# A change to a kernel

A Trainium2 kernel in Tile for eight cores. Each change is traced through the code before it is run; then its result is given, and at the end why.

## The inputs

From the reference program:

~~~python
kernel_name = 'mk_audio_tower_d1_tok_audfeat512_r4_ef332b'
~~~

The reference program's inputs, by name, type and shape, before any split over the cores:

~~~text
x: bfloat16 [8, 375, 23]
L0_tok_W: bfloat16 [128, 115]
L0_tok_b: bfloat16 [128]
L0_attn_ln_g: bfloat16 [128]
L0_attn_ln_b: bfloat16 [128]
L0_attn_w_qkv: bfloat16 [128, 1536]
L0_attn_w_out: bfloat16 [512, 128]
L0_attn_b_out: bfloat16 [128]
L0_attn_w_res: bfloat16 [8, 1, 33, 1]
L0_ffn_positions: bfloat16 [128, 128]
L0_ffn_scales: bfloat16 [128]
L0_ffn_value_weight: bfloat16 [128, 128, 128]
L0_ffn_out_W: bfloat16 [128, 128]
L0_ffn_out_b: bfloat16 [128]
~~~

## The kernel

This version passes the check below. Parts that the changes do not touch are left out, as marked.

~~~python
import ml_dtypes
import numpy as np
import concourse.bass as bass
from concourse import mybir
from concourse.kernels.custom_comms.operand import get_peer_info
from concourse.libnrt import ArmIdentity
F = mybir.dt.float32
B = mybir.dt.bfloat16
H = mybir.dt.float16
ACT = mybir.ActivationFunctionType
ALU = mybir.AluOpType
AX = mybir.AxisListType
PAD = 13
N = 384
NTOK = 2968.0
EPS = 1e-5
HALVES = (slice(0, 64), slice(64, 128))
def input_shard_spec():
    return {"x": (("core_a", "core_b", "hbm"), None, None)}
def kernel(tc, ins, outs):
    nc = tc.nc
    out = outs[0]
    GROUP = [list(range(8))]
    PA = {ArmIdentity(k, n=128).logical: ArmIdentity(k, n=128).pa for k in range(128)}
    v, s, g, pe, sp = nc.vector, nc.scalar, nc.gpsimd, nc.tensor, nc.sync
# ... lines 26 to 41 left out
    sdram = nc.inline_tensor(sn, name="stab")
    def mm(o, l, r, start=True, stop=True, **k):
        return pe.matmul(o, l, r, start=start, stop=stop, **k)
    def quad(o, l, r, pairs, start=True, stop=True):
        for j, p in enumerate(pairs):
            for sl in HALVES:
                mm(o[sl, j, :], l(sl, p), r(sl, p), start=start, stop=stop, skip_group_check=True)
    ENG = mybir.EngineType
    with (
        nc.allow_low_precision(reason="fp32 inside, rounded once on output"),
        tc.manual_schedule(engines={ENG.SP, ENG.PE, ENG.DVE, ENG.Activation, ENG.Pool}),
        tc.sbuf_pool(name="cst", bufs=1) as cp,
        tc.sbuf_pool(name="wk", bufs=3) as wp,
        tc.sbuf_pool(name="pk", bufs=4) as kp,
        tc.sbuf_pool(name="yk", bufs=6) as yp,
        tc.psum_pool(name="psa", bufs=3) as pa,
        tc.psum_pool(name="psb", bufs=3) as pb,
        tc.psum_pool(name="psc", bufs=1) as pc,
        tc.tile_pool(name="dr", bufs=1, space=bass.MemoryType.DRAM) as dp,
    ):
        cnt = [0]
        def T(shape, dt, name):
            return cp.tile(shape, dt, name=name)
        def ps(name, shape=(128, 512), dt=F, tag="w"):
            cnt[0] += 1
            pool = {"w": pa, "y": pb, "z": pc, "j": pc}[tag]
            return pool.tile(list(shape), dt, name=f"{name}_{cnt[0]}", tag=tag)
        s.preload_act_table_set("natural_log_exp_and_others")
        xw = T([128, 3, 115], B, "xw")
        xin = ins["x"]
        sp.dma_start(out=xw[PAD:128, 0, :], in_=bass.AP(xin, 0, [[23, 115], [1, 115]]))
        sp.dma_start(out=xw[:, 1:3, :], in_=bass.AP(xin, 115 * 23, [[23, 128], [128 * 23, 2], [1, 115]]))
        tokW = T([128, 115], B, "tokW")
        s.dma_start(out=tokW[:], in_=ins["L0_tok_W"][:])
        cols = T([128, 3], B, "cols")
        s.dma_start(out=cols[:, 0:1], in_=ins["L0_tok_b"][:].unsqueeze(1))
        wqkv = T([128, 1536], B, "wqkv")
        sp.dma_start(out=wqkv[:], in_=ins["L0_attn_w_qkv"][:])
        pos = T([128, 128], B, "pos")
        sp.dma_start(out=pos[:], in_=ins["L0_ffn_positions"][:])
        oW = T([128, 128], B, "oW")
        sp.dma_start(out=oW[:], in_=ins["L0_ffn_out_W"][:])
        sel2 = T([32, 3], F, "sel2")
        sp.dma_start(out=sel2[:], in_=sdram[:])
        ct = T([128, 258], B, "ct")
        sp.dma_start(out=ct[:], in_=cdram[:])
        colg = T([128, 2], B, "colg")
        sp.dma_start(out=colg[:, 0:1], in_=ins["L0_attn_ln_g"][:].unsqueeze(1))
        sp.dma_start(out=colg[:, 1:2], in_=ins["L0_attn_ln_b"][:].unsqueeze(1))
        wres = T([8, 33], B, "wres")
        sp.dma_start(out=wres[:], in_=ins["L0_attn_w_res"][:].rearrange("h a k b -> h (a k b)"))
# ... lines 93 to 96 left out
        ident = T([128, 128], B, "ident")
# ... lines 98 to 105 left out
        idf = T([128, 128], F, "idf")
# ... lines 107 to 110 left out
        for sl in HALVES:
# ... lines 112 to 120 left out
        epsc = T([128, 3], F, "epsc")
# ... lines 122 to 124 left out
        mone = T([128, 1], F, "mone")
# ... lines 126 to 128 left out
        V = T([128, 8, 16, 128], B, "V")
        gat = T([128, 3, 8, 128], B, "gat")
        blk = T([8, 8, 64], B, "blk")
        g.affine_select(
            blk[:], onesb[0:8, 0:64].unsqueeze(1).to_broadcast([8, 8, 64]), [[-1, 8], [0, 64]], ALU.is_equal, 0.0,
            base=0, channel_multiplier=1,
        )
        sel = T([128, 24, 16, 8], B, "sel")
        selv = sel[:].rearrange("p a i j -> p a (i j)")
        idx = ident[:].rearrange("p (j d) -> p d j", d=16)
        idn = ident[:].rearrange("p (i g) -> p g i", g=8)
        cen = T([128, 128], B, "cen")
        g.tensor_scalar(cen[:], ident[:], -1.0 / 128, None, ALU.add)
        for i in range(13):
            g.tensor_copy(sel[:, 0:16, i, :], idx)
        jk = [None]
        def warm(n):
            for _ in range(n):
                if jk[0] is None:
                    jk[0] = ps("junk", tag="j")
                mm(jk[0][:, 0:128], wsrc[:, 0:128], wsrc[:, 0:128], skip_group_check=True)
        warm(28)
        HF = 192
        pT = ps("pT", (128, 512), B)
        pe.transpose(pT[0:115, 0:128], xw[:, 0, :], ident[:])
        pe.transpose(pT[0:115, 384:512], tokW[:], ident[:])
        for t in (1, 2):
            pe.transpose(pT[0:115, t * 128 : (t + 1) * 128], xw[:, t, :], ident[:])
        wxT = T([115, 512], B, "wxT")
        v.tensor_copy(wxT[:], pT[0:115, :])
# ... lines 159 to 195 left out
        mm(psm[:], arow[:], sel2[:])
        mkq = T([128, 4, 2, 128], B, "mkq")
        mqk = T([128, 4, 2, 128], B, "mqk")
        pwm = []
        for a, b in ((4, 0), (0, 4)):
            for q, sl in enumerate(HALVES):
                pw = ps("pw", (128, 4, 128), tag="y") if len(pwm) < 3 else ps("pw", (128, 4, 128), tag="z")
                for p in range(4):
                    mm(pw[:, p, :], wT[sl, a + p, :], wT[sl, b + p, :])
                pwm.append(pw)
        bn = T([128, 5], F, "bn")
        v.tensor_copy(bn[:, 3:4], psm[:, 0:1])
        v.tensor_scalar(bn[:, 0:1], psm[:, 0:1], psm[:, 1:2], EPS, ALU.mult, ALU.add)
        s.activation(bn[:, 1:2], psm[:, 2:3], ACT.Ln, bias=bn[:, 0:1])
        s.activation(bn[:, 2:3], bn[:, 1:2], ACT.Exp, scale=-0.5)
        for dst, q, pw in ((mkq, 0, pwm[0]), (mkq, 1, pwm[1])):
            s.copy(dst[:, :, q, :], pw[:])
        warm(16)
        hn = T([128, N], H, "hn")
        pht = [ps("pht", (128, 128), H) for t in range(3)]
        for t in range(3):
            v.tensor_scalar(
                hn[:, t * 128 : (t + 1) * 128], hr[:, t * 128 : (t + 1) * 128], bn[:, 3:4], bn[:, 2:3],
                ALU.subtract, ALU.mult,
            )
            pe.transpose(pht[t][:], hn[:, t * 128 : (t + 1) * 128], idh[:])
        wout = T([128, 4, 128], B, "wout")
        g.tensor_copy(wout[0:1, 0, 0:1], arow[0:1, 0:1])
        gf = T([128, 3], F, "gf")
        g.tensor_copy(gf[:, 0:2], colg[:])
# ... lines 226 to 228 left out
        sp.dma_start(out=wout[:], in_=ins["L0_attn_w_out"][:].rearrange("(a p) c -> p a c", p=128))
        wzd = dp.tile([8, 287], B, name="wzd")
        toep = T([128, 8, 160], B, "toep")
        g.tensor_copy(wz[:, 127:160], wres[:, ::-1])
        sp.dma_start(out=wzd[:], in_=wz[:])
        wzt = wzd[:]
        rows = T([128, 3, 128], B, "rows")
        sp.dma_start(out=rows[:, 0, :], in_=ins["L0_attn_b_out"][:].partition_broadcast(128))
        sp.dma_start(out=rows[:, 1, :], in_=ins["L0_ffn_scales"][:].partition_broadcast(128))
        sp.dma_start(out=rows[:, 2, :], in_=ins["L0_ffn_out_b"][:].partition_broadcast(128))
        sp.dma_start(out=toep[:], in_=bass.AP(wzt.tensor, wzt.offset, [[1, 128], [287, 8], [1, 160]]))
# ... lines 240 to 247 left out
        def lns(t):
            v.bn_stats(st6[:, t, :], pht[t][:])
        def lna(t):
            v.bn_aggr(mv[:, t, :], st6[:, t, :])
            s.activation(lw[:, t : t + 1], mv[:, t, 1:2], ACT.Ln, bias=epsc[:, 1:2], scale=1.0 + EPS)
            s.activation(lw[:, 3 + t : 4 + t], lw[:, t : t + 1], ACT.Exp, scale=-0.5)
        def lnx(t):
            v.tensor_scalar(xn[:, t, :], pht[t][:], mv[:, t, 0:1], lw[:, 3 + t : 4 + t], ALU.subtract, ALU.mult)
        lns(0), lna(0), lns(1), lna(1), lnx(0), lns(2), lna(2), lnx(1), lnx(2)
        s.copy(mqk[:, :, 0, :], pwm[2][:])
        s.copy(mqk[:, :, 1, :], pwm[3][:])
        posT = T([128, 128], B, "posT")
        pos0 = T([128, 128], B, "pos0")
        posq = T([128, 128], B, "posq")
        posb = T([128, 128], F, "posb")
        oWT = T([128, 128], B, "oWT")
        pf_ = ps("pT3", (128, 256), B, tag="y")
        pe.transpose(pf_[:, 0:128], pos[:], ident[:])
        pe.transpose(pf_[:, 128:256], oW[:], ident[:])
        warm(20)
        pxl = ps("pxl", (128, 64), tag="z")
        for t in range(3):
            mm(pxl[:], xn[:, t, :], ct[:, t * 64 : (t + 1) * 64], start=t == 0, stop=t == 2)
        xl = T([128, 64], B, "xl")
        v.scalar_tensor_tensor(xl[:], pxl[:], gf[:, 2:3], cntb[:], ALU.mult, ALU.add)
        hs = T([128, 3, 128], F, "hs")
        for t in range(3):
            s.copy(hs[:, t, :], pht[t][:])
        s.activation(lw[:, 6:9], mv[:, :, 1], ACT.Ln, bias=epsc[:, 0:1])
        s.activation(lw[:, 9:12], lw[:, 6:9], ACT.Exp, scale=-0.5)
        s.copy(pos0[:], pf_[:, 0:128])
        s.copy(oWT[:], pf_[:, 128:256])
        hx = T([128, 3, 128], F, "hx")
        def hx_t(t):
            g.tensor_scalar(hx[:, t, :], hs[:, t, :], mv[:, t, 0:1], lw[:, 9 + t : 10 + t], ALU.subtract, ALU.mult)
        hx_t(0)
        pxT = ps("pxT", (128, N), B)
# ... lines 285 to 299 left out
        for q, sl in enumerate(HALVES):
# ... lines 301 to 318 left out
        U = T([128, 4, 128], H, "U")
# ... lines 320 to 323 left out
        a1 = T([128, 4, N], B, "a1")
        resT = T([128, 4, N], B, "resT")
        P_ = {}
        def tl(t):
            return slice(t * 128, (t + 1) * 128)
        def pv_mm(t):
            P_["v", t] = ps("pv", tag="j" if t == 1 else "w")
            mm(P_["v", t][:], xnR[:, tl(t)], wqkv[:, 1024:1536])
        def pv_ev(t):
            s.copy(vt[:, t, :], P_["v", t][:])
        def p3_mm(p):
            P_["3", p] = ps("p3", (128, N))
            mm(P_["3", p][:], hm[:, tl(p)], xnR[:])
        def p3_mx(p):
            v.tensor_reduce(m3[:, p : p + 1], P_["3", p][:], axis=AX.X, op=ALU.max, negate=True)
        def p3_ex(p):
            s.activation(
                e3r[:, p, :], P_["3", p][:], ACT.Exp, bias=m3[:, p : p + 1], accum_out=m3[:, 4 + p : 5 + p]
            )
        def e3_T(t):
            P_["e3", t] = ps("p3t", (128, 512), B)
            for p in range(4):
                pe.transpose(P_["e3", t][:, tl(p)], e3r[:, p, tl(t)], ident[:])
        def e3_ev(t, e):
            (s.copy if e else v.tensor_copy)(e3[:, t, :], P_["e3", t][:])
        def w3_mm(ps_):
            if "w3" not in P_:
                P_["w3"] = ps("pw3", (128, 4, 64))
            for p in ps_:
                for t in range(3):
                    for q, sl in enumerate(HALVES):
                        c0 = p * 128 + q * 64
                        mm(P_["w3"][sl, p, :], vt[:, t, c0 : c0 + 64], e3[:, t, c0 : c0 + 64], start=t == 0,
                           stop=t == 2, skip_group_check=True)
        def u_mm():
            P_["u"] = ps("pu0", (128, 4, 128))
            quad(P_["u"], lambda sl, p: w3[sl, p, :], lambda sl, p: wout[sl, p, :], range(4))
        def u_ev():
            v.tensor_tensor(U[:], P_["u"][:], r3[:].unsqueeze(2).to_broadcast([128, 4, 128]), op=ALU.mult)
        def p1_mm(t):
            P_["1", t] = ps("p1")
            mm(P_["1", t][:], xnT[:, tl(t)], gm[:], stop=False, skip_group_check=True)
        def p1_mx(t):
            v.tensor_reduce(
                m1[:, t, :], P_["1", t][:].rearrange("p (a b) -> p a b", a=8), axis=AX.X, op=ALU.max, negate=True
            )
        def p1_T(ts_):
            jk[0] = None
            P_["m"] = ps("pm", (8, 256), tag="j")
            for k, t in enumerate(ts_):
                mm(P_["m"][:, k * 128 : (k + 1) * 128], m1[:, t, :], ident[:])
        def p1_Te(ts_):
            v.tensor_copy(
                m1T[:, ts_[0] : ts_[-1] + 1, :].rearrange("p a b -> p (a b)"), P_["m"][:, 0 : len(ts_) * 128]
            )
        def p1_sub(t):
            mm(P_["1", t][:], m1T[:, t, :], blk[:].rearrange("p a b -> p (a b)"), start=False, skip_group_check=True)
        def e1_ex(t):
            s.activation(e1[:, t, :], P_["1", t][:], ACT.Exp)
            e1_sum(t)
        def e1_sum(t):
            src_ = e1[:, t, :].rearrange("p (a b) -> p a b", a=8)
            w_ = 32
            while w_:
                g.tensor_tensor(sq1[:, t, :, 0:w_], src_[:, :, 0:w_], src_[:, :, w_ : 2 * w_], op=ALU.add)
                src_ = sq1[:, t]
                w_ //= 2
        def e1_rec(t):
            e1v = e1[:, t, :].rearrange("p (a b) -> p a b", a=8)
            v.reciprocal(sq1[:, t, :, 1:2], sq1[:, t, :, 0:1])
            g.tensor_tensor(e1v, e1v, sq1[:, t, :, 1:2].to_broadcast([128, 8, 64]), op=ALU.mult)
        def a1_T(t):
            P_["a", t] = ps("pa1", (128, 4, 128), B)
            for p in range(4):
                pe.transpose(P_["a", t][:, p, :], e1[:, t, tl(p)], ident[:])
        def a1_ev(t):
            v.tensor_copy(a1[:, :, tl(t)], P_["a", t][:])
        def cv_mm(p):
            pr = P_["c", p] = ps("pr", (128, N), tag="j")
            for t in range(3):
                lo_c = max(0, t * 128 - 16)
                hi_c = min(N, t * 128 + 144)
                q0 = lo_c - (t * 128 - 16)
                for q, sl in enumerate(HALVES):
                    c0 = p * 128 + q * 64
                    mm(pr[sl, lo_c:hi_c], vt[:, t, c0 : c0 + 64], toep[:, 2 * p + q, q0 : q0 + hi_c - lo_c],
                       start=t == 0, stop=t == 2, skip_group_check=True)
        def cv_ev(p):
            s.copy(resT[:, p, :], P_["c", p][:])
        def ro_mm(t):
            P_["o", t] = ps("po", (128, 128))
            mm(P_["o", t][:], idf[:], hx[:, t, :], stop=False)
            for p in range(4):
                mm(P_["o", t][:], resT[:, p, tl(t)], wout[:, p, :], start=False, stop=False)
        def fw_q():
            P_["q"] = ps("pq", (128, 256), tag="j")
            mm(P_["q"][:, 0:128], cen[:], pos0[:])
            mm(P_["q"][:, 128:256], onesb[:], posq[:])
        def fw_qe():
            s.mul(posT[:], P_["q"][:, 0:128], -2.0)
            s.copy(posb[:], P_["q"][:, 128:256])
            g.memset(gat[:], 0.0)
        bg = {
            "0A": lambda: (p3_mm(0), p1_mm(2), p3_mx(0)),
            "0G": lambda: (p3_mm(1), fw_q()),
            "0B": lambda: (p3_ex(0), fw_qe(), p1_mx(2)),
            "1A": lambda: (p1_T((2,)), p1_Te((2,)), p3_mx(1)),
            "1G": lambda: (p3_mm(2), p1_sub(2)),
            "1B": lambda: (e1_ex(2), p3_ex(1), e1_rec(0), p3_mx(2)),
            "2A": lambda: (p3_mm(3),),
            "2G": lambda: (cv_mm(0),),
            "2B": lambda: (p3_ex(2), cv_ev(0), e1_rec(1), p3_mx(3)),
            "3A": lambda: (cv_mm(1),),
            "3G": lambda: (a1_T(0),),
            "3B": lambda: (p3_ex(3), cv_ev(1), a1_ev(0)),
            "4A": lambda: (cv_mm(2), a1_T(1), e1_rec(2), a1_ev(1)),
            "4G": lambda: (e3_T(0), e3_T(1)),
            "4B": lambda: (e3_ev(0, 1), cv_ev(2), e3_ev(1, 0)),
            "5A": lambda: (e3_T(2), cv_mm(3), e3_ev(2, 0)),
            "5G": lambda: (w3_mm(range(4)),),
            "5B": lambda: (s.copy(w3[:], P_["w3"][:]), cv_ev(3), v.reciprocal(r3[:], m3[:, 4:8])),
            "6A": lambda: (a1_T(2), u_mm(), a1_ev(2), u_ev()),
            "6G": lambda: (ro_mm(0), ro_mm(1), ro_mm(2)),
        }
        p1_mm(0)
        p1_mm(1)
        p1_mx(0)
        p1_mx(1)
        pv_mm(0)
        pv_mm(1)
        pv_ev(0)
        pv_ev(1)
        v.reciprocal(sm[:, 8:12], sm[:, 4:8])
        rcol = T([128, 4, 2], H, "rcol")
        v.tensor_tensor(
            rcol[:],
            ct[:, 256:258].unsqueeze(1).to_broadcast([128, 4, 2]),
            sm[:, 8:12].unsqueeze(2).to_broadcast([128, 4, 2]),
            op=ALU.mult,
# ... lines 463 to 475 left out
        paT = ps("paT", (128, 4, 64), H, tag="y")
# ... lines 477 to 479 left out
        g.tensor_tensor(hx[:], hx[:], rows[:, 0:1, :].to_broadcast([128, 3, 128]), op=ALU.add)
        aT = T([128, 4, 64], H, "aT")
        s.copy(aT[:], paT[:])
        p1_T((0, 1))
        pv_mm(2)
        p1_Te((0, 1))
        PR = ((0, 1), (2, 3))
        G16 = T([128, 4, 64], H, "G16")
        pG = []
        for q in range(2):
            pg_ = ps("pG", (128, 2, 64), tag="y")
            quad(pg_, lambda sl, p: aT[sl, p, :], lambda sl, p: aT[sl, p, :], PR[q])
            pG.append(pg_)
        v.tensor_copy(G16[:, 0:2, :], pG[0][:])
        s.copy(G16[:, 2:4, :], pG[1][:])
        p1_sub(0)
        p1_sub(1)
        s.activation(posq[:], pos0[:], ACT.Square)
        pv_ev(2)
        e1_ex(0)
        e1_ex(1)
        pGG = []
        for q in range(2):
            pg_ = ps("pGG", (128, 2, 64), tag="y")
            quad(pg_, lambda sl, p: G16[sl, p, :], lambda sl, p: G16[sl, p, :], PR[q])
            pGG.append(pg_)
        g.tensor_copy(V[0:1, 0:8, 0, 0:1], cmg[0:1, 0:8].unsqueeze(2))
        vsrc = ins["L0_ffn_value_weight"]
        for a in range(8):
            sp.dma_start(
                out=V[:, a].rearrange("p d e -> p (d e)"),
                in_=bass.AP(vsrc, a * 16384, [[131072, 16], [2048, 8], [1, 2048]]),
            )
        pcm = ps("pcm", (128, 16), tag="z")
        mm(pcm[:], onesf[:], cmg[:])
        cv = T([128, 4], F, "cv")
        v.tensor_reduce(cv[:, 0:1], pcm[:], axis=AX.X, op=ALU.max)
        v.reciprocal(cv[:, 1:2], cv[:, 0:1])
        R = []
        gt = T([128, 4, 64], F, "gt")
        v.tensor_scalar(gt[:], G16[:], cv[:, 1:2], -3.5, ALU.mult, ALU.mult)
        v.tensor_tensor(cv[:, 3:4], cv[:, 1:2], cv[:, 1:2], op=ALU.mult)
        Y = []
        for q in range(2):
            y = yp.tile([128, 2, 64], H, name="Y", tag=f"Y{q}")
            s.activation(y[:], G16[:, 2 * q : 2 * q + 2, :], ACT.Copy, scale=cv[:, 1:2])
            Y.append(y)
        for q in range(2):
            r_ = yp.tile([128, 2, 64], H, name="R", tag=f"R{q}")
            v.scalar_tensor_tensor(r_[:], pGG[q][:], cv[:, 3:4], gt[:, 2 * q : 2 * q + 2, :], ALU.mult, ALU.add)
            R.append(r_)
        Z = yp.tile([128, 4, 64], H, name="Z", tag="Z")
        s.activation(Z[:], an[:], ACT.Copy, scale=cv[:, 1:2])
        def zfin(R, S, Z):
            pz = ps("pzz2", (128, 4, 64), tag="z")
            for sl in HALVES:
                mm(pz[sl], i3p[sl, :], Z[sl], start=True, stop=False, skip_group_check=True)
            for sl in HALVES:
                mm(pz[sl], i275[sl, :], S[sl], start=False, stop=False, skip_group_check=True)
            quad(pz, lambda sl, p: R[p // 2][sl, p % 2, :], lambda sl, p: S[sl, p, :], range(4), start=False)
            Zn = yp.tile([128, 4, 64], H, name="Z", tag="Z")
            s.mul(Zn[:], pz[:], 0.25)
            return Zn
        S = Rp = None
        for it in range(6):
            if it:
# ... lines 546 to 550 left out
                for q in range(2):
                    r_ = yp.tile([128, 2, 64], H, name="R", tag=f"R{q}")
                    v.scalar_tensor_tensor(r_[:], Y[q][:], -3.5, pz[q][:], ALU.mult, ALU.add)
                    R.append(r_)
                Z = zfin(Rp, S, Z)
# ... lines 556 to 558 left out
            if it < 5:
# ... lines 560 to 565 left out
                for q in range(2):
# ... lines 567 to 569 left out
                    y = yp.tile([128, 2, 64], H, name="Y", tag=f"Y{q}")
# ... lines 571 to 575 left out
            S = yp.tile([128, 4, 64], H, name="S", tag="S")
            v.scalar_tensor_tensor(S[:], Z[:], 3.5, pzz[:], ALU.mult, ALU.subtract)
            bg[f"{it}B"]()
            Y = Yn
        bg["6A"]()
        Z = zfin(R, S, Z)
        bg["6G"]()
        P = T([128, 4, 128], B, "P")
        for q in range(2):
            pP = ps("pP", (128, 2, 128), tag="y")
            quad(pP, lambda sl, p: Z[sl, p, :], lambda sl, p: U[sl, p, :], PR[q])
            (s.copy if q else v.tensor_copy)(P[:, 2 * q : 2 * q + 2, :], pP[:])
        h2 = T([128, 3, 128], F, "h2")
        h2b = T([128, 3, 128], F, "h2b")
        mv2 = T([128, 3, 2], F, "mv2")
        st2 = T([128, 3, 6], F, "st2")
        f2 = T([128, 3, 8], F, "f2")
        xf = T([128, 3, 128], B, "xf")
        at = T([128, 3, 128], B, "at")
        XR = T([128, 3, 16, 128], B, "XR")
        AR = T([128, 3, 8, 128], B, "AR")
        xd = [dp.tile([128, 128], B, name=f"xd{t}") for t in range(3)]
        ad = [dp.tile([128, 128], B, name=f"ad{t}") for t in range(3)]
        h2h = T([128, 3, 128], B, "h2h")
        def head(t):
            sl = tl(t)
            po = P_["o", t][:]
            for p in range(4):
                mm(po, a1[:, p, sl], P[:, p, :], start=False, stop=p == 3)
            yield
            if t:
                s.copy(h2[:, t, :], po)
                s.copy(h2h[:, t, :], po)
                po = h2[:, t, :]
                yield
            else:
                v.tensor_copy(h2h[:, t, :], po)
            v.bn_stats(st2[:, t, :], po)
            v.bn_aggr(mv2[:, t, :], st2[:, t, :])
            pxf = ps("pxf", (128, 128), B, tag="y")
            pe.transpose(pxf[:], h2h[:, t, :], ident[:])
            g.tensor_scalar(f2[:, t, 7:8], mv2[:, t, 1:2], EPS, None, ALU.add)
            g.tensor_tensor(f2[:, t, 2:3], f2[:, t, 7:8], mone[:], op=ALU.pow)
            g.tensor_scalar(f2[:, t, 3:4], mv2[:, t, 1:2], f2[:, t, 2:3], 128.0, ALU.mult, ALU.mult)
            yield
            hT = wp.tile([128, 128], B, name="hT", tag="hT")
            v.tensor_copy(hT[:], pxf[:])
            pd = ps("pd", (128, 128), tag="z")
            mm(pd[:], hT[:], posT[:])
            s.activation(f2[:, t, 0:1], mv2[:, t, 1:2], ACT.Ln, bias=epsc[:, 0:1])
            s.activation(f2[:, t, 1:2], f2[:, t, 0:1], ACT.Exp, scale=-0.5)
            yield
            d2 = wp.tile([128, 128], F, name="d2", tag="d2")
            v.scalar_tensor_tensor(d2[:], pd[:], f2[:, t, 1:2], posb[:], ALU.mult, ALU.add)
            v.tensor_scalar(d2[:], d2[:], f2[:, t, 3:4], 1e-12, ALU.add, ALU.max)
            v.tensor_scalar(xf[:, t, :], po, mv2[:, t, 0:1], f2[:, t, 1:2], ALU.subtract, ALU.mult)
            if t:
                g.tensor_tensor(h2b[:, t, :], po, rows[:, 2, :], op=ALU.add)
            else:
                v.tensor_tensor(h2b[:, t, :], po, rows[:, 2, :], op=ALU.add)
            yield
            s.activation(d2[:], d2[:], ACT.Ln)
            s.activation(d2[:], d2[:], ACT.Exp, scale=0.5)
            s.activation(d2[:], d2[:], ACT.Ln, bias=epsc[:, 2:3])
            s.activation(d2[:], d2[:], ACT.Exp, scale=-1.0)
            pxr = []
            pxf = ps("pxf", (128, 128), B, tag="y")
            pe.transpose(pxf[:], xf[:, t, :], ident[:])
            xfT = wp.tile([128, 128], B, name="xfT", tag="xfT")
            if t == 0:
                v.tensor_copy(xfT[:], pxf[:])
                for q in range(4):
                    if q < 3:
                        pxr.append(ps("pxr", (128, 4, 128)))
                    else:
                        pxr.append(ps("pxr", (128, 4, 128), tag="y"))
                    for k in range(4):
                        mm(pxr[q][:, k, :], selv[:, q * 4 + k, :], xfT[:])
            yield
            v.tensor_tensor(d2[:], d2[:], rows[:, 1, :], op=ALU.mult)
            v.tensor_reduce(f2[:, t, 4:5], d2[:], axis=AX.X, op=ALU.max, negate=True)
            if t:
                s.copy(xfT[:], pxf[:])
                sp.dma_start(out=xd[t][:], in_=xfT[:])
                xdt = xd[t][:]
                sp.dma_start(
                    out=XR[:, t].rearrange("p d e -> p (d e)"),
                    in_=bass.AP(xdt.tensor, xdt.offset, [[0, 16], [2048, 8], [1, 2048]]),
                )
            else:
                s.copy(XR[:, t, 8:12, :], pxr[2][:])
            yield
            s.activation(at[:, t, :], d2[:], ACT.Exp, bias=f2[:, t, 4:5], accum_out=f2[:, t, 5:6])
            if t == 0:
                v.tensor_copy(XR[:, t, 0:4, :], pxr[0][:])
                v.tensor_copy(XR[:, t, 4:8, :], pxr[1][:])
            yield
            pat = ps("pat", (128, 128), B, tag="z" if t else "w")
            pe.transpose(pat[:], at[:, t, :], ident[:])
            atT = wp.tile([128, 128], B, name="atT", tag="atT")
            (s.copy if t else v.tensor_copy)(atT[:], pat[:])
            if t:
                sp.dma_start(out=ad[t][:], in_=atT[:])
                adt = ad[t][:]
                sp.dma_start(
                    out=AR[:, t].rearrange("p d e -> p (d e)"),
                    in_=bass.AP(adt.tensor, adt.offset, [[1024, 16], [0, 8], [1, 1024]]),
                )
            else:
                par = [ps("par", (128, w_, 128), tag=g_) for w_, g_ in ((1, "y"), (4, "w"), (3, "w"))]
                for k in range(8):
                    q = (k + 3) // 4
                    mm(par[q][:, (k + 3) % 4 if q else 0, :], selv[:, 16 + k, :], atT[:])
                s.copy(XR[:, t, 12:16, :], pxr[3][:])
                v.tensor_copy(AR[:, t, 0:1, :], par[0][:])
                s.copy(AR[:, t, 1:5, :], par[1][:])
                s.copy(AR[:, t, 5:8, :], par[2][:])
            v.reciprocal(f2[:, t, 6:7], f2[:, t, 5:6])
        C0 = (12, 0, 0)
        def prod(t, ng):
            c = C0[t]
            pr_ = kp.tile([128, 16, 128], B, name="prod", tag="prod")
            P_["pr", t, ng] = pr_
            cuts = (0, 5, 13) if t == 0 and ng == 0 else (0, 13)
            for a, b in zip(cuts, cuts[1:]):
                v.tensor_tensor(
                    pr_[:, a:b, c:], XR[:, t, a:b, c:], AR[:, t, ng : ng + 1, c:].to_broadcast([128, b - a, 128 - c]),
                    op=ALU.mult,
                )
            g.tensor_tensor(
                pr_[:, 13:16, c:], XR[:, t, 13:16, c:], AR[:, t, ng : ng + 1, c:].to_broadcast([128, 3, 128 - c]),
                op=ALU.mult,
            )
        def mats(t, ng):
            c = C0[t]
            if ng == 0:
                P_["pf", t] = ps("pf", (128, 128), tag="y")
            for dg in range(16):
                mm(P_["pf", t][:, c:], V[:, ng, dg, :], P_["pr", t, ng][:, dg, c:], start=ng == 0 and dg == 0,
                   stop=ng == 7 and dg == 15)
        def fin1(t):
            c = C0[t]
            fT = P_["fT", t] = wp.tile([128, 128], B, name="fT", tag="fT")
            if c:
                g.memset(fT[:, 0:c], 0.0)
            s.copy(fT[:, c:], P_["pf", t][:, c:])
        def fin2(t):
            py = ps("py", (128, 128), tag="y")
            mm(py[:], P_["fT", t][:], oWT[:])
            v.scalar_tensor_tensor(gat[:, t, 0], py[:], f2[:, t, 6:7], h2b[:, t, :], ALU.mult, ALU.add)
        OUTS = ((0, 115), (115, 243), (243, 371))
        with tc.collective(replica_groups=GROUP, shared_outs=[gat[:]], sems=3) as cc:
            first_send = [True]
            def send(t):
                for arm in tc.SwitchCoreId([mybir.EngineType.Pool], n=128):
                    r = arm.logical % 8
                    root = arm.logical - r
                    if r:
                        info = get_peer_info(arm.pa, PA[root])
                        cc.remote_dma(
                            gat[:, t, r],
                            gat[:, t, 0],
                            remote_sem=cc.sems[t],
                            pid=info.peer_pid,
                            routing_id=info.peer_routing_id,
                            dma_engine_mask=info.peer_dma_mask,
                        )
                    else:
                        if first_send[0]:
                            cc.wait_entry_barrier(synchronizes=[])
                        n_in = sum(
                            bin(get_peer_info(PA[root + q], arm.pa).peer_dma_mask).count("1") for q in range(1, 8)
                        )
                        cc.wait_inc(cc.sems[t], n_in, acquire=[gat[:, t]])
                first_send[0] = False
                a, b = OUTS[t]
                sp.dma_start(
                    out=out[:, a:b, :].rearrange("r t c -> t r c"), in_=gat[PAD if t == 0 else 0 : 128, t]
                )
            hd = [head(t) for t in range(3)]
            def adv(t, n=1):
                for _ in range(n):
                    next(hd[t], None)
            adv(0, 2)
            adv(1)
            adv(2)
            adv(0)
            adv(1)
            adv(2)
            warm(6)
            adv(0)
            adv(0)
            adv(1)
            warm(4)
            adv(0)
            warm(4)
            adv(0)
            warm(8)
            adv(0)
            seq = [(t, ng) for t in range(3) for ng in range(8)]
            AHEAD = 3
            for i in range(len(seq) + AHEAD):
                if i < len(seq):
                    prod(*seq[i])
                if i >= AHEAD:
                    t, ng = seq[i - AHEAD]
                    mats(t, ng)
                    if t and ng == 0:
                        fin1(t - 1)
                    if t and ng == 1:
                        fin2(t - 1)
                        send(t - 1)
                adv(1)
                adv(2)
            fin1(2)
            fin2(2)
            send(2)
~~~

## The check

Each version is built for the chip and then run in the instruction-level simulator with its race detector on. The run must end, and the outputs must be finite and agree with the reference within bounds. A version can fail by a data race, a semaphore race, a deadlock, NaN or inf, wrong values, a read of memory that it has not written, or a refusal by the build. The simulator fills memory that was never written with NaN and refuses most reads of bytes that still belong to an earlier tile. Tile gives a tile its slot at its first write; tiles of one tag take their slots in the order in which the code first writes them, while other ready work may be reordered; a deadlock over slots is found when the kernel is built.

## Change 1, to the kernel above

~~~diff
--- before.py
+++ after.py
@@ -60,10 +60,13 @@
         tc.tile_pool(name="dr", bufs=1, space=bass.MemoryType.DRAM) as dp,
     ):
         cnt = [0]
+        jk = [None]
         def T(shape, dt, name):
             return cp.tile(shape, dt, name=name)
         def ps(name, shape=(128, 512), dt=F, tag="w"):
             cnt[0] += 1
+            if tag == "j":
+                jk[0] = None
             pool = {"w": pa, "y": pb, "z": pc, "j": pc}[tag]
             return pool.tile(list(shape), dt, name=f"{name}_{cnt[0]}", tag=tag)
         s.preload_act_table_set("natural_log_exp_and_others")
@@ -141,7 +144,6 @@
         g.tensor_scalar(cen[:], ident[:], -1.0 / 128, None, ALU.add)
         for i in range(13):
             g.tensor_copy(sel[:, 0:16, i, :], idx)
-        jk = [None]
         def warm(n):
             for _ in range(n):
                 if jk[0] is None:
@@ -208,7 +210,7 @@
         v.tensor_scalar(bn[:, 0:1], psm[:, 0:1], psm[:, 1:2], EPS, ALU.mult, ALU.add)
         s.activation(bn[:, 1:2], psm[:, 2:3], ACT.Ln, bias=bn[:, 0:1])
         s.activation(bn[:, 2:3], bn[:, 1:2], ACT.Exp, scale=-0.5)
-        for dst, q, pw in ((mkq, 0, pwm[0]), (mkq, 1, pwm[1])):
+        for dst, q, pw in ((mkq, 0, pwm[0]), (mkq, 1, pwm[1]), (mqk, 1, pwm[3])):
             s.copy(dst[:, :, q, :], pw[:])
         warm(16)
         hn = T([128, N], H, "hn")
@@ -255,7 +257,6 @@
             v.tensor_scalar(xn[:, t, :], pht[t][:], mv[:, t, 0:1], lw[:, 3 + t : 4 + t], ALU.subtract, ALU.mult)
         lns(0), lna(0), lns(1), lna(1), lnx(0), lns(2), lna(2), lnx(1), lnx(2)
         s.copy(mqk[:, :, 0, :], pwm[2][:])
-        s.copy(mqk[:, :, 1, :], pwm[3][:])
         posT = T([128, 128], B, "posT")
         pos0 = T([128, 128], B, "pos0")
         posq = T([128, 128], B, "posq")
@@ -264,7 +265,7 @@
         pf_ = ps("pT3", (128, 256), B, tag="y")
         pe.transpose(pf_[:, 0:128], pos[:], ident[:])
         pe.transpose(pf_[:, 128:256], oW[:], ident[:])
-        warm(20)
+        warm(34)
         pxl = ps("pxl", (128, 64), tag="z")
         for t in range(3):
             mm(pxl[:], xn[:, t, :], ct[:, t * 64 : (t + 1) * 64], start=t == 0, stop=t == 2)
@@ -411,10 +412,19 @@
         def cv_ev(p):
             s.copy(resT[:, p, :], P_["c", p][:])
         def ro_mm(t):
-            P_["o", t] = ps("po", (128, 128))
-            mm(P_["o", t][:], idf[:], hx[:, t, :], stop=False)
-            for p in range(4):
-                mm(P_["o", t][:], resT[:, p, tl(t)], wout[:, p, :], start=False, stop=False)
+            n = 2 if t else 1
+            P_["o", t] = ps("po", (128, n, 128))
+            mm(P_["o", t][:], idf[:], hx[:, t : t + n, :], stop=False, skip_group_check=True)
+            for k in range(n):
+                for p in range(4):
+                    mm(P_["o", t][:, k, :], resT[:, p, tl(t + k)], wout[:, p, :], start=False, stop=False,
+                       skip_group_check=True)
+        def po_mm(t):
+            n = 2 if t else 1
+            for k in range(n):
+                for p in range(4):
+                    mm(P_["o", t][:, k, :], a1[:, p, tl(t + k)], P[:, p, :], start=False, stop=p == 3,
+                       skip_group_check=True)
         def fw_q():
             P_["q"] = ps("pq", (128, 256), tag="j")
             mm(P_["q"][:, 0:128], cen[:], pos0[:])
@@ -424,13 +434,13 @@
             s.copy(posb[:], P_["q"][:, 128:256])
             g.memset(gat[:], 0.0)
         bg = {
-            "0A": lambda: (p3_mm(0), p1_mm(2), p3_mx(0)),
-            "0G": lambda: (p3_mm(1), fw_q()),
-            "0B": lambda: (p3_ex(0), fw_qe(), p1_mx(2)),
-            "1A": lambda: (p1_T((2,)), p1_Te((2,)), p3_mx(1)),
-            "1G": lambda: (p3_mm(2), p1_sub(2)),
+            "0A": lambda: (p3_mm(0), warm(4), p3_mx(0)),
+            "0G": lambda: (p1_mm(2), warm(2)),
+            "0B": lambda: (e1_ex(1), p3_ex(0), p1_mx(2)),
+            "1A": lambda: (p3_mm(1), p1_T((2,)), p1_Te((2,)), p3_mx(1)),
+            "1G": lambda: (p3_mm(2), p1_sub(2), warm(2)),
             "1B": lambda: (e1_ex(2), p3_ex(1), e1_rec(0), p3_mx(2)),
-            "2A": lambda: (p3_mm(3),),
+            "2A": lambda: (p3_mm(3), warm(2), s.activation(posq[:], pos0[:], ACT.Square)),
             "2G": lambda: (cv_mm(0),),
             "2B": lambda: (p3_ex(2), cv_ev(0), e1_rec(1), p3_mx(3)),
             "3A": lambda: (cv_mm(1),),
@@ -443,7 +453,7 @@
             "5G": lambda: (w3_mm(range(4)),),
             "5B": lambda: (s.copy(w3[:], P_["w3"][:]), cv_ev(3), v.reciprocal(r3[:], m3[:, 4:8])),
             "6A": lambda: (a1_T(2), u_mm(), a1_ev(2), u_ev()),
-            "6G": lambda: (ro_mm(0), ro_mm(1), ro_mm(2)),
+            "6G": lambda: (fw_q(), fw_qe(), ro_mm(0)),
         }
         p1_mm(0)
         p1_mm(1)
@@ -492,12 +502,9 @@
             pG.append(pg_)
         v.tensor_copy(G16[:, 0:2, :], pG[0][:])
         s.copy(G16[:, 2:4, :], pG[1][:])
+        pv_ev(2)
+        warm(2)
         p1_sub(0)
-        p1_sub(1)
-        s.activation(posq[:], pos0[:], ACT.Square)
-        pv_ev(2)
-        e1_ex(0)
-        e1_ex(1)
         pGG = []
         for q in range(2):
             pg_ = ps("pGG", (128, 2, 64), tag="y")
@@ -512,6 +519,8 @@
             )
         pcm = ps("pcm", (128, 16), tag="z")
         mm(pcm[:], onesf[:], cmg[:])
+        p1_sub(1)
+        warm(8)
         cv = T([128, 4], F, "cv")
         v.tensor_reduce(cv[:, 0:1], pcm[:], axis=AX.X, op=ALU.max)
         v.reciprocal(cv[:, 1:2], cv[:, 0:1])
@@ -530,6 +539,7 @@
             R.append(r_)
         Z = yp.tile([128, 4, 64], H, name="Z", tag="Z")
         s.activation(Z[:], an[:], ACT.Copy, scale=cv[:, 1:2])
+        e1_ex(0)
         def zfin(R, S, Z):
             pz = ps("pzz2", (128, 4, 64), tag="z")
             for sl in HALVES:
@@ -597,100 +607,155 @@
         xd = [dp.tile([128, 128], B, name=f"xd{t}") for t in range(3)]
         ad = [dp.tile([128, 128], B, name=f"ad{t}") for t in range(3)]
         h2h = T([128, 3, 128], B, "h2h")
-        def head(t):
-            sl = tl(t)
-            po = P_["o", t][:]
-            for p in range(4):
-                mm(po, a1[:, p, sl], P[:, p, :], start=False, stop=p == 3)
-            yield
-            if t:
-                s.copy(h2[:, t, :], po)
-                s.copy(h2h[:, t, :], po)
-                po = h2[:, t, :]
-                yield
-            else:
-                v.tensor_copy(h2h[:, t, :], po)
-            v.bn_stats(st2[:, t, :], po)
-            v.bn_aggr(mv2[:, t, :], st2[:, t, :])
+        def rep_a(t, atT, tags, evs):
+            cuts = (0, 1, 5, 8) if len(tags) == 3 else (0, 4, 8)
+            for q, (a, b) in enumerate(zip(cuts, cuts[1:])):
+                par = ps("par", (128, b - a, 128), tag=tags[q])
+                for k in range(a, b):
+                    mm(par[:, k - a, :], selv[:, 16 + k, :], atT)
+                evs.append((AR[:, t, a:b, :], par))
+        hT = T([128, 3, 128], B, "hT")
+        xfT = T([128, 3, 128], B, "xfT")
+        atT = T([128, 3, 128], B, "atT")
+        dd = T([128, 3, 128], F, "dd")
+        def head0():
+            po_mm(0)
+            ro_mm(1)
+            po = P_["o", 0][:, 0, :]
+            v.tensor_copy(h2h[:, 0, :], po)
+            v.bn_stats(st2[:, 0, :], po)
+            v.bn_aggr(mv2[:, 0, :], st2[:, 0, :])
             pxf = ps("pxf", (128, 128), B, tag="y")
-            pe.transpose(pxf[:], h2h[:, t, :], ident[:])
-            g.tensor_scalar(f2[:, t, 7:8], mv2[:, t, 1:2], EPS, None, ALU.add)
-            g.tensor_tensor(f2[:, t, 2:3], f2[:, t, 7:8], mone[:], op=ALU.pow)
-            g.tensor_scalar(f2[:, t, 3:4], mv2[:, t, 1:2], f2[:, t, 2:3], 128.0, ALU.mult, ALU.mult)
-            yield
-            hT = wp.tile([128, 128], B, name="hT", tag="hT")
-            v.tensor_copy(hT[:], pxf[:])
+            pe.transpose(pxf[:], h2h[:, 0, :], ident[:])
+            po_mm(1)
+            v.tensor_copy(hT[:, 0, :], pxf[:])
             pd = ps("pd", (128, 128), tag="z")
-            mm(pd[:], hT[:], posT[:])
-            s.activation(f2[:, t, 0:1], mv2[:, t, 1:2], ACT.Ln, bias=epsc[:, 0:1])
-            s.activation(f2[:, t, 1:2], f2[:, t, 0:1], ACT.Exp, scale=-0.5)
-            yield
-            d2 = wp.tile([128, 128], F, name="d2", tag="d2")
-            v.scalar_tensor_tensor(d2[:], pd[:], f2[:, t, 1:2], posb[:], ALU.mult, ALU.add)
-            v.tensor_scalar(d2[:], d2[:], f2[:, t, 3:4], 1e-12, ALU.add, ALU.max)
-            v.tensor_scalar(xf[:, t, :], po, mv2[:, t, 0:1], f2[:, t, 1:2], ALU.subtract, ALU.mult)
-            if t:
-                g.tensor_tensor(h2b[:, t, :], po, rows[:, 2, :], op=ALU.add)
-            else:
-                v.tensor_tensor(h2b[:, t, :], po, rows[:, 2, :], op=ALU.add)
-            yield
-            s.activation(d2[:], d2[:], ACT.Ln)
-            s.activation(d2[:], d2[:], ACT.Exp, scale=0.5)
-            s.activation(d2[:], d2[:], ACT.Ln, bias=epsc[:, 2:3])
-            s.activation(d2[:], d2[:], ACT.Exp, scale=-1.0)
+            mm(pd[:], hT[:, 0, :], posT[:])
+            s.activation(f2[:, 0, 0:1], mv2[:, 0, 1:2], ACT.Ln, bias=epsc[:, 0:1])
+            s.activation(f2[:, 0, 1:2], f2[:, 0, 0:1], ACT.Exp, scale=-0.5)
+            v.tensor_scalar(f2[:, 0, 7:8], mv2[:, 0, 1:2], EPS, None, ALU.add)
+            v.reciprocal(f2[:, 0, 2:3], f2[:, 0, 7:8])
+            v.tensor_scalar(f2[:, 0, 3:4], f2[:, 0, 2:3], mv2[:, 0, 1:2], 128.0, ALU.mult, ALU.mult)
+            b_h2()
+            warm(8)
+            v.scalar_tensor_tensor(dd[:, 0, :], pd[:], f2[:, 0, 1:2], posb[:], ALU.mult, ALU.add)
+            v.tensor_scalar(dd[:, 0, :], dd[:, 0, :], f2[:, 0, 3:4], 1e-12, ALU.add, ALU.max)
+            v.tensor_scalar(xf[:, 0, :], po, mv2[:, 0, 0:1], f2[:, 0, 1:2], ALU.subtract, ALU.mult)
+            b_T()
+            pxf = ps("pxf", (128, 128), B, tag="y")
+            pe.transpose(pxf[:], xf[:, 0, :], ident[:])
+            s.activation(dd[:, 0, :], dd[:, 0, :], ACT.Ln)
+            s.activation(dd[:, 0, :], dd[:, 0, :], ACT.Exp, scale=0.5)
+            v.tensor_copy(xfT[:, 0, :], pxf[:])
+            v.tensor_tensor(h2b[:, 0, :], po, rows[:, 2, :], op=ALU.add)
+            s.activation(dd[:, 0, :], dd[:, 0, :], ACT.Ln, bias=epsc[:, 2:3])
+            s.activation(dd[:, 0, :], dd[:, 0, :], ACT.Exp, scale=-1.0)
+            b_bn()
             pxr = []
-            pxf = ps("pxf", (128, 128), B, tag="y")
-            pe.transpose(pxf[:], xf[:, t, :], ident[:])
-            xfT = wp.tile([128, 128], B, name="xfT", tag="xfT")
-            if t == 0:
-                v.tensor_copy(xfT[:], pxf[:])
-                for q in range(4):
-                    if q < 3:
-                        pxr.append(ps("pxr", (128, 4, 128)))
-                    else:
-                        pxr.append(ps("pxr", (128, 4, 128), tag="y"))
-                    for k in range(4):
-                        mm(pxr[q][:, k, :], selv[:, q * 4 + k, :], xfT[:])
-            yield
-            v.tensor_tensor(d2[:], d2[:], rows[:, 1, :], op=ALU.mult)
-            v.tensor_reduce(f2[:, t, 4:5], d2[:], axis=AX.X, op=ALU.max, negate=True)
-            if t:
-                s.copy(xfT[:], pxf[:])
-                sp.dma_start(out=xd[t][:], in_=xfT[:])
+            for q in range(4):
+                pxr.append(ps("pxr", (128, 4, 128), tag="y" if q == 3 else "w"))
+                for k in range(4):
+                    mm(pxr[q][:, k, :], selv[:, q * 4 + k, :], xfT[:, 0, :])
+            v.tensor_tensor(dd[:, 0, :], dd[:, 0, :], rows[:, 1, :], op=ALU.mult)
+            v.tensor_reduce(f2[:, 0, 4:5], dd[:, 0, :], axis=AX.X, op=ALU.max, negate=True)
+            b_hT()
+            s.activation(at[:, 0, :], dd[:, 0, :], ACT.Exp, bias=f2[:, 0, 4:5], accum_out=f2[:, 0, 5:6])
+            v.tensor_copy(XR[:, 0, 0:4, :], pxr[0][:])
+            v.tensor_copy(XR[:, 0, 4:8, :], pxr[1][:])
+            s.copy(XR[:, 0, 8:12, :], pxr[2][:])
+            b_pd()
+            warm(1)
+            pat = ps("pat", (128, 128), B)
+            pe.transpose(pat[:], at[:, 0, :], ident[:])
+            v.tensor_copy(atT[:, 0, :], pat[:])
+            s.copy(XR[:, 0, 12:16, :], pxr[3][:])
+            evs = []
+            rep_a(0, atT[:, 0, :], ("y", "w", "w"), evs)
+            v.tensor_copy(evs[0][0], evs[0][1][:])
+            for o_, i_ in evs[1:]:
+                s.copy(o_, i_[:])
+        def b_h2():
+            s.copy(h2[:, 1:3, :], P_["o", 1][:])
+            s.copy(h2h[:, 1:3, :], P_["o", 1][:])
+        def b_T():
+            P_["hT"] = ps("phT", (128, 2, 128), B, tag="y")
+            for k in range(2):
+                pe.transpose(P_["hT"][:, k, :], h2h[:, 1 + k, :], ident[:])
+        def b_bn():
+            for t in (1, 2):
+                v.bn_stats(st2[:, t, :], h2[:, t, :])
+            for t in (1, 2):
+                v.bn_aggr(mv2[:, t, :], st2[:, t, :])
+            g.tensor_scalar(f2[:, 1:3, 7:8], mv2[:, 1:3, 1:2], EPS, None, ALU.add)
+            g.tensor_tensor(f2[:, 1:3, 2:3], f2[:, 1:3, 7:8], mone[:].unsqueeze(1).to_broadcast([128, 2, 1]), op=ALU.pow)
+            g.tensor_tensor(f2[:, 1:3, 3:4], f2[:, 1:3, 2:3], mv2[:, 1:3, 1:2], op=ALU.mult)
+            g.tensor_scalar(f2[:, 1:3, 3:4], f2[:, 1:3, 3:4], 128.0, None, ALU.mult)
+        def b_hT():
+            s.copy(hT[:, 1:3, :], P_["hT"][:])
+            s.activation(f2[:, 1:3, 0:1], mv2[:, 1:3, 1:2], ACT.Ln, bias=epsc[:, 0:1])
+            s.activation(f2[:, 1:3, 1:2], f2[:, 1:3, 0:1], ACT.Exp, scale=-0.5)
+            g.tensor_tensor(f2[:, 1:3, 6:7], f2[:, 1:3, 1:2], mv2[:, 1:3, 0:1], op=ALU.mult)
+            g.tensor_scalar(f2[:, 1:3, 6:7], f2[:, 1:3, 6:7], -1.0, None, ALU.mult)
+            g.tensor_tensor(
+                h2b[:, 1:3, :], h2[:, 1:3, :], rows[:, 2:3, :].to_broadcast([128, 2, 128]), op=ALU.add
+            )
+        def b_pd():
+            P_["pd"] = ps("pd", (128, 2, 128), tag="z")
+            for k in range(2):
+                mm(P_["pd"][:, k, :], hT[:, 1 + k, :], posT[:])
+        def b_xf():
+            for t in (1, 2):
+                s.activation(xf[:, t, :], h2[:, t, :], ACT.Identity, bias=f2[:, t, 6:7], scale=f2[:, t, 1:2])
+        def b_xT():
+            P_["xT"] = ps("pxT", (128, 2, 128), B)
+            for k in range(2):
+                pe.transpose(P_["xT"][:, k, :], xf[:, 1 + k, :], ident[:])
+        def b_xe():
+            s.copy(xfT[:, 1:3, :], P_["xT"][:])
+            for t in (1, 2):
+                sp.dma_start(out=xd[t][:], in_=xfT[:, t, :])
                 xdt = xd[t][:]
                 sp.dma_start(
                     out=XR[:, t].rearrange("p d e -> p (d e)"),
                     in_=bass.AP(xdt.tensor, xdt.offset, [[0, 16], [2048, 8], [1, 2048]]),
                 )
-            else:
-                s.copy(XR[:, t, 8:12, :], pxr[2][:])
-            yield
-            s.activation(at[:, t, :], d2[:], ACT.Exp, bias=f2[:, t, 4:5], accum_out=f2[:, t, 5:6])
-            if t == 0:
-                v.tensor_copy(XR[:, t, 0:4, :], pxr[0][:])
-                v.tensor_copy(XR[:, t, 4:8, :], pxr[1][:])
-            yield
-            pat = ps("pat", (128, 128), B, tag="z" if t else "w")
-            pe.transpose(pat[:], at[:, t, :], ident[:])
-            atT = wp.tile([128, 128], B, name="atT", tag="atT")
-            (s.copy if t else v.tensor_copy)(atT[:], pat[:])
-            if t:
-                sp.dma_start(out=ad[t][:], in_=atT[:])
-                adt = ad[t][:]
-                sp.dma_start(
-                    out=AR[:, t].rearrange("p d e -> p (d e)"),
-                    in_=bass.AP(adt.tensor, adt.offset, [[1024, 16], [0, 8], [1, 1024]]),
+        def b_d2():
+            for t in (1, 2):
+                v.scalar_tensor_tensor(
+                    dd[:, t, :], P_["pd"][:, t - 1, :], f2[:, t, 1:2], posb[:], ALU.mult, ALU.add
                 )
-            else:
-                par = [ps("par", (128, w_, 128), tag=g_) for w_, g_ in ((1, "y"), (4, "w"), (3, "w"))]
-                for k in range(8):
-                    q = (k + 3) // 4
-                    mm(par[q][:, (k + 3) % 4 if q else 0, :], selv[:, 16 + k, :], atT[:])
-                s.copy(XR[:, t, 12:16, :], pxr[3][:])
-                v.tensor_copy(AR[:, t, 0:1, :], par[0][:])
-                s.copy(AR[:, t, 1:5, :], par[1][:])
-                s.copy(AR[:, t, 5:8, :], par[2][:])
-            v.reciprocal(f2[:, t, 6:7], f2[:, t, 5:6])
+            for t in (1, 2):
+                v.tensor_scalar(dd[:, t, :], dd[:, t, :], f2[:, t, 3:4], 1e-12, ALU.add, ALU.max)
+        def b_ln():
+            d_ = dd[:, 1:3, :]
+            s.activation(d_, d_, ACT.Ln)
+            s.activation(d_, d_, ACT.Exp, scale=0.5)
+            s.activation(d_, d_, ACT.Ln, bias=epsc[:, 2:3])
+            s.activation(d_, d_, ACT.Exp, scale=-1.0)
+        def b_mx():
+            d_ = dd[:, 1:3, :]
+            v.tensor_tensor(d_, d_, rows[:, 1:2, :].to_broadcast([128, 2, 128]), op=ALU.mult)
+            v.tensor_reduce(f2[:, 1:3, 4:5], d_, axis=AX.X, op=ALU.max, negate=True)
+            for t in (1, 2):
+                s.activation(at[:, t, :], dd[:, t, :], ACT.Exp, bias=f2[:, t, 4:5], accum_out=f2[:, t, 5:6])
+        def b_aT():
+            P_["aT"] = ps("paT", (128, 2, 128), B, tag="z")
+            for k in range(2):
+                pe.transpose(P_["aT"][:, k, :], at[:, 1 + k, :], ident[:])
+            s.copy(atT[:, 1:3, :], P_["aT"][:])
+            sp.dma_start(out=ad[2][:], in_=atT[:, 2, :])
+            adt = ad[2][:]
+            sp.dma_start(
+                out=AR[:, 2].rearrange("p d e -> p (d e)"),
+                in_=bass.AP(adt.tensor, adt.offset, [[1024, 16], [0, 8], [1, 1024]]),
+            )
+        def b_ar():
+            evs = []
+            rep_a(1, atT[:, 1, :], ("w", "w"), evs)
+            for o_, i_ in evs:
+                s.copy(o_, i_[:])
+        def b_rz():
+            v.reciprocal(f2[:, :, 6:7], f2[:, :, 5:6])
         C0 = (12, 0, 0)
         def prod(t, ng):
             c = C0[t]
@@ -752,41 +817,26 @@
                 sp.dma_start(
                     out=out[:, a:b, :].rearrange("r t c -> t r c"), in_=gat[PAD if t == 0 else 0 : 128, t]
                 )
-            hd = [head(t) for t in range(3)]
-            def adv(t, n=1):
-                for _ in range(n):
-                    next(hd[t], None)
-            adv(0, 2)
-            adv(1)
-            adv(2)
-            adv(0)
-            adv(1)
-            adv(2)
-            warm(6)
-            adv(0)
-            adv(0)
-            adv(1)
-            warm(4)
-            adv(0)
-            warm(4)
-            adv(0)
-            warm(8)
-            adv(0)
+            head0()
+            dv = {1: (b_d2, b_ln), 3: (b_mx,), 5: (b_rz,)}
+            pl = {0: (b_xf, b_xT, b_xe), 4: (b_aT,), 5: (b_ar,)}
             seq = [(t, ng) for t in range(3) for ng in range(8)]
             AHEAD = 3
             for i in range(len(seq) + AHEAD):
-                if i < len(seq):
-                    prod(*seq[i])
                 if i >= AHEAD:
                     t, ng = seq[i - AHEAD]
                     mats(t, ng)
+                    for f in pl.get(i - AHEAD, ()):
+                        f()
                     if t and ng == 0:
                         fin1(t - 1)
                     if t and ng == 1:
                         fin2(t - 1)
                         send(t - 1)
-                adv(1)
-                adv(2)
+                if i < len(seq):
+                    prod(*seq[i])
+                    for f in dv.get(i, ()):
+                        f()
             fin1(2)
             fin2(2)
             send(2)
~~~

### Trace

1. The diff, hunk by hunk.
   - `jk` moves above `ps`, and `ps` clears `jk[0]` for tag "j".
   - The `mqk[:, :, 1, :]` copy from `pwm[3]` (tag z) moves earlier; `warm(20)` becomes `warm(34)`.
   - `ro_mm` makes one tile for t=0 and one `(128, 2, 128)` tile for t=1,2; `po_mm` is new.
   - The `bg` table: `p1_mm(2)`, `p3_mm(1)`, `e1_ex(1)`, `fw_q`, `fw_qe`, the `posq` Square and `ro_mm` move; warms are added.
   - `pv_ev(2)`, `p1_sub(1)` and `e1_ex(0)` move around the `pGG` block.
   - The `head` generators become `head0` and the `b_*` helpers, with `hT`, `xfT`, `atT`, `dd` in `cst`. `rep_a` is new, and AR for t=1 comes from matmuls.
   - The main loop runs `mats` before `prod`, with tables `pl` and `dv`.

2. Junk tile: can `warm` write a tile whose bank has gone to another "j" tile? `ps(..., tag="j")` clears `jk[0]`, and `warm` assigns its return value afterwards, so the junk handle survives only until the next "j" tile. First trip: `p1_T((0, 1))` makes `pm`, `p1_Te` reads it, then `warm(2)` makes a new junk tile. Middle: `p1_T((2,))` replaces it, `p1_Te((2,))` reads, and `warm(2)` in 1G makes another. Last: `fw_q` in 6G, read by `fw_qe`, then `warm(8)` in `head0`. Each reader is issued before the next "j" write. No stale write remains.

3. Tag w, three slots: does some first write need a slot whose last reader comes later?
   - Before the loop: p1_0, p1_1, and pv2 in the slot that pv0 left. `pv_ev(2)` frees it.
   - 0A: p3_0 takes it. 0G: p1_2 needs p1_0 released; `e1_ex(0)` is written before the loop, after `p1_sub(0)`.
   - 0B: `e1_ex(1)` and `p3_ex(0)` free two slots. 1A: p3_1; 1G: p3_2; p1_2 is still live, so three are held. 1B frees p1_2 and p3_1.
   - 2A: p3_3. 3G: pa1_0, after p3_2 went in 2B. 4A to 6A each evacuate before the next need.
   - 6G: po_0. `head0`: po_1. `pxr[0..2]` need po_1 freed by `b_h2` and po_0 freed by `h2b[:, 0, :]`, both written earlier. `pat` and two `par` follow the `XR` copies of `pxr[0..2]`.
   - In the loop `pxT` (i=3) and two `par` (i=8) find freed slots.
   Every release precedes in code; no cycle in w. The middle lines of the solver loop are left out, but the G entries already ran between A and B entries that depend on them.

4. Tags y and z. In `head0`, y holds `pxf` (freed by the `hT[:, 0, :]` copy), `phT` (held to `b_hT`), the second `pxf` (freed by the `xfT` copy), then `pxr[3]`. Live at `pxr[3]`: at most `phT`, `pxf`, `pxr[3]`, three. `par[0]` follows with the second `pxf` and `phT` released. `pf` and `py` then have room. Tag z: `pd` is read by the first `dd` instruction before `b_pd`; the second `pd` is read by `b_d2` at i=1; `paT` comes at i=7. These orders hold.

5. Accumulation for t=1,2: does a second start clear the first half? Only `mm(P_["o", t][:], idf[:], hx[:, t : t + n, :], stop=False, ...)` starts, over 256 columns (1 KiB, one bank). The Trainium skill's PSUM page says that a start clears the written-bits of the whole bank and that later matmuls without it add where bits are set. All eight `resT` matmuls and eight `a1` matmuls use `start=False`. `stop` at k=0, p=3 has no effect on the bits by the same page. Sums are complete before `b_h2` reads.

6. Moved producers. `posq` is written in 2A and read by `fw_q` in 6G. `posT` and `posb` are written in 6G and read in `head0`. `gat` is zeroed in 6G, still before the collective is entered and before `fin2` writes `gat[:, t, 0]`. `vt[:, 2]` is written before 2G. `e1_rec(0)` in 1B and `e1_rec(1)` in 2B follow their `e1_ex`. `mqk` has both halves written once.

7. `b_*` order in the loop. At i=1: prod, then `b_d2`, `b_ln`. At i=3: `b_xf`, `b_xT`, `b_xe`, then prod(0,3), then `b_mx`. At i=5: `b_rz`. At i=7: `b_aT`. At i=8: `b_ar`, then prod(1,0), which reads `AR[:, 1]` and `XR[:, 1]`, both written. At i=16 prod(2,0) reads `AR[:, 2]`, queued at i=7. Column 6 of `f2` is first the bias −mean·rstd and later the reciprocal: does `b_rz` overwrite it before `b_xf` reads? `b_xf` is written at i=3 and `b_rz` at i=5, and a tracked write-after-read orders them. `fin2(0)` reads column 6 at i=12.

8. Values. `Identity` with scale rstd and bias −mean·rstd equals the former subtract and multiply. For t=0, `reciprocal` of var+EPS equals the former power of −1. For t=1, AR uses the same `selv[:, 16 + k, :]` as t=0; `V` is common to both, so the layout agrees. `cuts` (0,4,8) gives 4·128·4 = 2048 bytes, one bank.

9. Operands and space. The new Pool operations touch only `f2`, `mv2`, `h2`, `rows`, `h2b`, all SBUF. DVE takes at most one PSUM tensor in `b_d2`. The skill's ScalarE page lists identity among the cheap fillers, as copy is. `tensor_reduce` writes `f2[:, 1:3, 4:5]`, two elements for two rows; whether the builder objects to the trailing 1 is not shown. Space: new constants are 768·3 + 1536 = 3840 bytes; the removed `wp` tags were 3·(256+512+256+256) = 3840. No growth.

10. `kp` has four slots. prod(i) needs prod(i−4) released; `mats(i−4)` was issued in the previous trip. At i=4, mats(0,1) runs before prod(0,4), which needs only mats(0,0). At i=26 only mats(2,7) remains, then `fin1(2)`, `fin2(2)`, `send(2)`.

11. Weighing: no fault was followed to a failure. The riskiest access is the first write of `pxr[0..2]` while both `po` tiles hold w slots; it closes by `v.tensor_tensor(h2b[:, 0, :], po, ...)` and `b_h2()` being written before it. The remaining doubt is in unprinted loop lines and operand-shape checks. The forecast is a pass.

Verdict before the run: it passes the check (chance of passing: 79 in 100).

### Result

The version passed the check.

## Why change 1 passed

A near version deadlocked:

~~~text
concourse.bass_interp.DeadlockException: Deadlock detected!
Tile pr_59_834 (needed by I-835, InstMatmult from kernel.py::44) is waiting for a slot of tag 'j' of pool 'psc' (bufs=1); all of that tag's slots are held by junk_51_753.
If the tiles on a line above must be live at the same time, raise bufs= for their tag or give some of them another tag.
Core 0, ins I-836, InstMatmult from kernel.py::44 deadlocked waiting for instruction I-835, InstMatmult from kernel.py::44 to start in instruction I-836
Core 0, ins I-837, InstMatmult from kernel.py::44 deadlocked waiting for instruction I-836, InstMatmult from kernel.py::44 to start in instruction I-837
~~~

From that version to this one:

~~~diff
--- before.py
+++ after.py
@@ -61,8 +61,11 @@
     ):
         cnt = [0]
+        jk = [None]
         def T(shape, dt, name):
             return cp.tile(shape, dt, name=name)
         def ps(name, shape=(128, 512), dt=F, tag="w"):
             cnt[0] += 1
+            if tag == "j":
+                jk[0] = None
             pool = {"w": pa, "y": pb, "z": pc, "j": pc}[tag]
             return pool.tile(list(shape), dt, name=f"{name}_{cnt[0]}", tag=tag)
@@ -142,5 +145,4 @@
         for i in range(13):
             g.tensor_copy(sel[:, 0:16, i, :], idx)
-        jk = [None]
         def warm(n):
             for _ in range(n):
@@ -817,13 +819,9 @@
                 )
             head0()
-            dv = {1: (b_d2, b_ln), 4: (b_mx,), 6: (b_rz,)}
-            pl = {0: (b_xf, b_xT, b_xe), 5: (b_aT,), 6: (b_ar,)}
+            dv = {1: (b_d2, b_ln), 3: (b_mx,), 5: (b_rz,)}
+            pl = {0: (b_xf, b_xT, b_xe), 4: (b_aT,), 5: (b_ar,)}
             seq = [(t, ng) for t in range(3) for ng in range(8)]
             AHEAD = 3
             for i in range(len(seq) + AHEAD):
-                if i < len(seq):
-                    prod(*seq[i])
-                    for f in dv.get(i, ()):
-                        f()
                 if i >= AHEAD:
                     t, ng = seq[i - AHEAD]
@@ -836,4 +834,8 @@
                         fin2(t - 1)
                         send(t - 1)
+                if i < len(seq):
+                    prod(*seq[i])
+                    for f in dv.get(i, ()):
+                        f()
             fin1(2)
             fin2(2)
~~~

The easiest place to break is the junk tile that `warm` keeps in `jk[0]`. Tag "j" lies in pool `psc`, `bufs=1`, and is shared by `pv` (t=1), `pm`, every `pr` and `pq`. A tile keeps its slot until its last accessor. PE runs in the code's order under this manual schedule, as the message's chain of matmuls waiting on I-835 suggests.

The change puts `warm` calls in 1G and 2A, before `cv_mm(0)` in 2G, and `warm(8)` in `head0` after it. In the near version only `p1_T` cleared `jk[0]`, so the 1G junk was still the target of `warm(8)`. `pr` could not get the slot until those matmuls ran, and they stand behind `pr` on PE. The message names the waiting tile and the holder: `pr_59_834`, needed by I-835, waits for tag 'j', held by `junk_51_753`. In the printed lines the first `pr` is that of `cv_mm(0)` in 2G, and the junk opened last before it is that of 1G.

Here `if tag == "j": jk[0] = None` in `ps` drops the handle at every "j" allocation. Junk from 1G ends with 2A, and `warm(8)` opens a new tile after `fw_qe` has read `pq`. The slot rule comes from the message and the account of Tile under "The check".

The loop lines that differ allocate no "j" tile and call no `warm`, so they play no part in this deadlock. They mend a second fault, which the message does not report: with `prod` first and `b_ar` under key 6 of `pl`, `b_ar` came at i=9, after prod(1,0) at i=8 and prod(1,1) at i=9 had read `AR[:, 1]`, which nothing had written. Now `b_ar` comes at i=8, before prod(1,0).

On a chip. No chip run of this version is shown, and a pass in the simulator leaves that open.

The trace in hindsight. The forecast was right. Step 2 decided it for tag "j", with "the junk handle survives only until the next "j" tile". Step 7 rightly placed `b_ar` before prod(1,0), the order that the near version lacked. Step 9 is false in one detail: the new Pool operations also read `mone`, in `b_bn`; `mone` is in SBUF too, so the step's conclusion stands. Step 2 has a gap: it asked about a stale write, not a slot cycle, and its walk goes from 1G straight to `fw_q` in 6G, skipping the four `cv_mm` tiles, where the near version stopped. Step 11 named the `pxr` writes as riskiest; the near run points to tag "j". Step 3 rested partly on left-out solver lines ("The middle lines of the solver loop are left out"). The result settles, for the checker, those lines and step 9's doubt about `f2[:, 1:3, 4:5]`.

To carry over. When a cached scratch tile shares a one-slot tag with other tiles and its uses are spread through the code, check that the handle is dropped before each other tile of that tag is first written.
